# A change to a kernel

A Trainium2 kernel in raw Bass. Each change is traced through the code before it is run; then its result is given, and at the end why.

## The inputs

From the reference program:

~~~python
kernel_name = 'mk_perceiver_d2_seqx_r4_f9fba0'
~~~

The reference program's inputs, by name, type and shape:

~~~text
x: float32 [1, 256, 512]
ctx_2048: float32 [1, 4096, 512]
L0_xattn_Wq: float32 [512, 2048]
L0_xattn_Wk: float32 [512, 2048]
L0_xattn_Wv: float32 [512, 2048]
L0_xattn_Wo: float32 [2048, 512]
L0_attn_W_qkv: float32 [512, 1536]
L0_attn_W_out: float32 [512, 512]
L0_attn_b_out: float32 [512]
L0_ffn_W_up: float32 [512, 512]
L0_ffn_W_down: float32 [512, 512]
L0_ffn_W_gate: float32 [8, 512]
L0_ffn_W_expert: float32 [512, 512]
L1_xattn_W_qkv: float32 [1536, 512]
L1_xattn_W_o: float32 [512, 512]
L1_xattn_beta_q: float32 []
L1_xattn_beta_k: float32 []
L1_xattn_gate: float32 []
L1_xattn_log_tau: float32 []
L1_attn_W_qkv: float32 [512, 1536]
L1_attn_b_qkv: float32 [1536]
L1_attn_W_proj: float32 [512, 512]
L1_attn_b_proj: float32 [512]
L1_ffn_router_w: float32 [64, 512]
L1_ffn_w1: float32 [64, 192, 512]
L1_ffn_v1: float32 [64, 192, 512]
L1_ffn_w2: float32 [64, 192, 512]
~~~

## The kernel

This version passes the check below. Parts that the changes do not touch are left out, as marked.

~~~python
from contextlib import ExitStack
import numpy as np
import concourse.bass as bass
from concourse import mybir
F32 = mybir.dt.float32
F32R = mybir.dt.float32r
BF16 = mybir.dt.bfloat16
U32 = mybir.dt.uint32
ALU = mybir.AluOpType
ACT = mybir.ActivationFunctionType
AX = mybir.AxisListType
P = 128
T, D = 256, 512
TT, DT = T // P, D // P
# ... lines 15 to 17 left out
NCH = NKV // CH
CT = CH // P
XH, XHD = 16, 128
SH, SHD = 16, 32
NE0 = 8
CLIP = 54
E, TOPK, FF, CAP = 64, 8, 192, 64
PAIRS = E // 2
HT = 2 * FF // P
EPS = 1e-5
KB = 1024
WORK = 128 * KB
# ... lines 30 to 32 left out
def matmuls(e, dst, terms):
    for n, (lhs, rhs) in enumerate(terms):
        last = e.matmul(dst, lhs, rhs, start=(n == 0), stop=(n == len(terms) - 1))
    return last
def three_pass(pairs):
    return [t for (lh, ll), (rh, rl) in pairs for t in ((lh, rh), (ll, rh), (lh, rl))]
class Steps:
    def __init__(self, sem):
        self.sem, self.count = sem, 0
    def done(self, instruction):
        self.count += 1
        instruction.then_inc(self.sem, 1)
    def wait(self, e):
        e.wait_ge(self.sem, self.count)
def build(nc, a, out):
    ctx = ExitStack()
    with ctx:
        def sems(names):
            return [ctx.enter_context(nc.semaphore(n)) for n in names.split()]
        def sb(name, shape, dt=F32, scope=ctx):
            return scope.enter_context(nc.sbuf_tensor(name, shape, dt))
# ... lines 54 to 61 left out
        xT = sb("xT", [P, DT, T])
        ident = sb("ident", [P, P])
        ones_col = sb("ones_col", [P, 1])
        half = sb("half", [P, TT])
        stats = sb("stats", [P, TT, 6])
        meanvar = sb("meanvar", [P, TT, 2])
        vareps = sb("vareps", [P, TT])
        rstd = sb("rstd", [P, TT])
        small = sb("small", [P, 8])
        flags = sb("flags", [P, 8], mybir.dt.int32)
        banks = [ctx.enter_context(nc.psum_tensor(f"bank{i}", [P, 512], F32)) for i in range(6)]
        twin = ctx.enter_context(nc.psum_tensor("bank67", [P, 1024], F32))
        consts_set, = sems("consts_set")
        ln_var, ln_rstd, ln_xn, ln_turned, ln_xT, vector_step = sems("ln_var ln_rstd ln_xn ln_turned ln_xT vector_step")
        own = Steps(vector_step)
        IDENT_SET, ATT_SET, LOW_ONES, MASKS_SET, SLOTS_COUNTED, SLOTS_SET, H_ZEROED = 4, (8, 9), 10, 12, 15, 17, 18
        def gpsimd_constants(e):
            e.memset(ident[:], 0.0).then_inc(consts_set, 1)
            e.memset(ones_col[:], 1.0).then_inc(consts_set, 1)
            e.memset(half[:], -0.5).then_inc(consts_set, 1)
# ... lines 82 to 121 stand in the diff
        LATE = XH - HPQ
# ... lines 123 to 144 left out
        xn0, = place(WORK, ("xn0", [P, TT, D], F32))
# ... lines 146 to 159 left out
        o_moved, sum_folded, sum_ready, sum_inverted, y_projected, x_added = sems(
            "o_moved sum_folded sum_ready sum_inverted y_projected x_added")
        K_BANK, O_BANK, V_BANKS, Q_BANK, Y_BANKS = 0, 2, (1, 3), 4, (5, 4)
# ... lines 163 to 190 left out
        def wv_piece(g, c):
            if g == 0:
                return wv_first[:], wv_hi[:], wv_lo[:], wv_in, 16, 1
            half = v_out[:, 2 * (c % 2):2 * (c % 2) + 2].rearrange("p q l d -> p (q l d)")
# ... lines 195 to 270 left out
        def tensor_cross(e):
# ... lines 272 to 296 left out
            def scores(h, j):
                n = h * NCH + j
                hi, lo, _ = k_place(n)
# ... lines 300 to 344 left out
            def finish_head(h):
# ... lines 346 to 349 left out
                if h:
                    e.wait_ge(x_added, TT * h)
                e.wait_ge(q_split, min(h + 3, XH))
                for i in range(TT):
                    t = e.matmul(banks[Y_BANKS[i]][:], oT[:, i * P:(i + 1) * P], wqo_raw[:], start=True, stop=True)
                t.then_inc(y_projected, 1)
# ... lines 356 to 362 stand in the diff
                if j:
# ... lines 364 to 404 left out
        def scalar_cross(e):
# ... lines 406 to 410 left out
            def round_wv(g, c=0):
                raw, hi, _, sem, value, _ = wv_piece(g, c)
# ... lines 413 to 429 left out
            def round_k(h, j):
                n = h * NCH + j
                hi, _, b = k_place(n)
# ... lines 433 to 454 left out
            def round_e(h, j):
# ... lines 456 to 461 left out
                e.copy(e_place(n)[0][:], S[:, j * CT:(j + 1) * CT, :]).then_inc(e_rounded, 1)
            def round_v(u):
# ... lines 464 to 467 left out
                e.copy(place_of[:, :, 0, :].bitcast(F32R), banks[b][:].rearrange("p (q d) -> p q d", q=HPQ)).then_inc(v_rounded, 1)
            def move_o(h):
                e.wait_ge(weighed, NCH * (h + 1))
                if h:
                    e.wait_ge(y_projected, h)
# ... lines 473 to 479 stand in the diff
            store_scores(0, 0)
# ... lines 481 to 553 left out
        def vector_cross(e):
            def split_wk(h):
                e.wait_ge(wk_rounded, h + 1)
                e.tensor_tensor(wk_lo[:], wk_raw[:], wk_hi[:].bitcast(F32), ALU.subtract).then_inc(wk_split, 1)
            def split_wv(g, c=0):
                raw, hi, lo, _, _, count = wv_piece(g, c)
# ... lines 560 to 571 left out
            def split_k(h, j):
                n = h * NCH + j
                hi, lo, b = k_place(n)
# ... lines 575 to 599 left out
            def sum_e(h, j):
# ... lines 601 to 607 left out
                else:
                    for m, two in enumerate((Sj[:, 0:2], Sj[:, 2:4])):
                        e.wait_ge(e_summed, summed(h, j - 1) + m)
                        e.tensor_tensor(esum[:], esum[:], two, ALU.add).then_inc(e_summed, 1)
            def split_e(h, j):
                n = h * NCH + j
                Sj = S[:, j * CT:(j + 1) * CT, :]
                hi, lo = e_place(n)
                e.wait_ge(e_rounded, n + 1)
                e.tensor_tensor(lo[:], Sj, hi[:].bitcast(F32), ALU.subtract).then_inc(e_split, 1)
            def split_v(u):
                place_of, b = v_places(u)
                e.wait_ge(v_rounded, u + 1)
                e.tensor_tensor(place_of[:, :, 1, :].bitcast(F32R), banks[b][:].rearrange("p (q d) -> p q d", q=HPQ),
                                place_of[:, :, 0, :].bitcast(F32), ALU.subtract).then_inc(v_split, 1)
            def fold_sum(h):
# ... lines 624 to 626 left out
                e.tensor_reduce(esum_t[:], esum[:].rearrange("p a t -> p t a"), AX.X, ALU.add).then_inc(sum_folded, 1)
            def invert_sum(h):
                e.wait_ge(sum_ready, h + 1)
# ... lines 630 to 643 stand in the diff
            split_wv(0)
            keep_max(0, 0)
            for j in range(NCH):
                if j:
                    split_k(0, j)
                    if j == NCH - 1:
                        split_wk(1)
# ... lines 651 to 735 left out
            own.wait(e)
            shift(h, 0)
            shift(h, 1)
            for j in range(NCH):
                split_e(h, j)
                if j == 0:
                    invert_sum(h - 1)
                    add_head(h - 1)
# ... lines 744 to 750 stand in the diff
                buf, sem, _ = v_ring(n)
# ... lines 752 to 792 left out
        CROSS_DONE = TT * XH
# ... lines 794 to 802 left out
        att_mem = (att_memory("l0_"), att_memory("l1_"))
        w_gate, w_router = place(WORK + 82 * KB, ("w_gate", [P, DT, NE0], F32), ("w_router", [P, DT, E], F32))
# ... lines 805 to 807 left out
        att_w_in = sems("att_wq_in att_wk_in att_wv_in")
        att_wout_in, att_b_in = sems("att_wout_in att_b_in")
        ATT_B, ATT_W = (16, 64), (16, 48)
        qk_projected, qk_moved, av_projected, av_moved = sems("qk_projected qk_moved av_projected av_moved")
# ... lines 812 to 815 left out
        att_out, att_added = sems("att_out att_added")
        W_BANK = twin[:, D:2 * D]
        def row_bank(r):
            return banks[r % 3][:]
        def turned_bank(r):
# ... lines 821 to 826 stand in the diff
                e.memset(ones_bf[:], 1.0).then_inc(consts_set, 1)
                e.memset(ones_32[:], 1.0).then_inc(consts_set, 1)
                e.wait_ge(consts_set, IDENT_SET)
                e.tensor_copy(ident_bf[:], ident[:]).then_inc(consts_set, 1)
        def sync_attention(e, k):
            w, w_out, b_out, b_qk, b_v = att_mem[k][:5]
            tag = ("l0_", "l1_")[k]
            for n in range(3):
                if k == 0:
                    e.wait_ge(e_split, NH - NCH + 2 * n + 2)
                else:
                    e.wait_ge(att_w_in[n], 32)
                    e.wait_ge(p_turns, NCH * (n // 2 + 1))
                e.dma_start(w[:, n], a[tag + "wqkv"][:, :, n * D:(n + 1) * D]).then_inc(att_w_in[n], 16)
# ... lines 841 to 849 left out
        def tensor_attention(e, k):
            w, w_out, _, _, _, xn, qkT, v, q8, k8, v8, eT, _, _, _, _ = att_mem[k]
# ... lines 852 to 885 left out
            def weigh_group(f):
# ... lines 887 to 896 left out
                for part in range(2):
                    for kt in range(TT):
                        for r in range(SHG):
                            h = SHG * f + r
                            lhs = vs[:, kt, h * SHD:(h + 1) * SHD] if part == 0 else ones_32[:]
# ... lines 902 to 920 stand in the diff
            else:
                e.wait_ge(qk_moved, 4 * (k + 1))
            scores(0, (0, 1, 2))
            stay_awake(e, W_BANK, 4)
# ... lines 925 to 943 left out
        def att_mags(k):
            xn, eT = att_mem[k][5], att_mem[k][11]
            return eT[:, RING - 2:RING, :].rearrange("p a b -> p (a b)"), xn[:].rearrange("p i d -> p (i d)")
        def scalar_attention(e, k):
# ... lines 948 to 966 left out
            def move_maxima(f):
# ... lines 968 to 970 left out
                e.copy(negsT[:, f % 2, :], turned_bank(0)[:, 0:T]).then_inc(as_moved, 1)
            def raise_head(f, r):
# ... lines 973 to 977 left out
                if k == 0 and h == RING - 2:
# ... lines 979 to 986 stand in the diff
            if k == 0:
# ... lines 988 to 990 left out
            if k == 0:
                scale_to_e4m3(1)
                for i in range(TT):
                    e.wait_ge(av_projected, i + 1)
                    e.copy(v[:, i, :], banks[4 + i][:]).then_inc(av_moved, 1)
# ... lines 996 to 1001 left out
        def vector_attention(e, k):
            _, _, b_out, _, b_v, xn, qkT, v, q8, k8, v8, _, inv, mx, rest, sc = att_mem[k]
# ... lines 1004 to 1034 left out
            def split_maxima(f):
# ... lines 1036 to 1040 left out
                own.wait(e)
                own.done(e.scalar_tensor_tensor(rest[:], mx[:, f % 2], -1.0, parts[:, :, :, 0], ALU.mult, ALU.subtract))
                own.wait(e)
                own.done(e.tensor_copy(parts[:, :, :, 1], rest[:]))
                own.wait(e)
                e.tensor_tensor(parts[:, :, :, 2], rest[:], parts[:, :, :, 1], ALU.subtract).then_inc(as_negs, 1)
            def normalise(f):
                e.wait_ge(as_weighed, 4 * k + f + 1)
                own.done(e.reciprocal(inv[:], W_BANK[:, T:2 * T]))
                own.wait(e)
# ... lines 1051 to 1061 stand in the diff
                largest(1)
                scales(1)
                own.done(e.tensor_tensor(sc[:, 9:10], sc[:, 3:4], sc[:, 4:5], ALU.mult))
                own.wait(e)
                own.done(e.tensor_scalar(sc[:, 9:10], sc[:, 9:10], A_SCALE, None, ALU.mult))
                round_to_e4m3(1, k8[:])
                largest(2)
            else:
                e.wait_ge(att_b_in, ATT_B[1])
                for i in range(TT):
                    e.wait_ge(av_projected, TT * k + i + 1)
                    e.tensor_tensor(v[:, i, :], banks[4 + i][:], b_v[:], ALU.add).then_inc(av_moved, 1)
# ... lines 1074 to 1077 left out
            if k == 0:
                scales(2)
                own.wait(e)
# ... lines 1081 to 1089 left out
            normalise(2)
            normalise(3)
# ... lines 1092 to 1102 stand in the diff
                e.wait_ge(mag_found, n + 1)
                e.partition_all_reduce(sc[:, n:n + 1], sc[:, 10 + n:11 + n], P, bass.bass_isa.ReduceOp.max).then_inc(mag_max, 1)
        w_up, w_down, w_exp, _, hT, xn3, g3 = place(
            WORK, ("w_up", [P, DT, D], F32), ("w_down", [P, DT, D], F32), ("w_exp", [P, DT, D], F32),
            ("gap_wout", [P, DT * D + 2 * D + 8], F32),
            ("hT", [P, DT, T], F32), ("xn3", [P, TT, D], F32), ("g3", [P, 64], F32))
        landed = {"w_up": (wk_in, 16 * XH + 16), "w_down": (wv_in, 16 * 2 * QUADS), "w_exp": (wqo_in, 16 * len(qo_order) + 16),
                  "w_gate": (x_in, 32), "w_q4": (att_w_in[0], 32), "w_o4": (att_w_in[1], 32), "scalars": (att_w_in[2], 32),
                  "router": (x_in, 48)}
        up_ready, up_moved, gate_ready, gate_best, gate_neg, gate_raised = sems(
            "up_ready up_moved gate_ready gate_best gate_neg gate_raised")
        exp_ready, exp_added, down_ready, ffn_added = sems("exp_ready exp_added down_ready ffn_added")
        def sync_ffn(e):
            e.wait_ge(av_projected, TT)
            e.dma_start(w_up[:], a["w_up"]).then_inc(wk_in, 16)
# ... lines 1118 to 1125 stand in the diff
                t = matmuls(e, banks[f // 2][:, f % 2 * T:(f % 2 + 1) * T],
# ... lines 1127 to 1164 stand in the diff
                e.wait_ge(gate_best, i + 1)
                e.tensor_scalar(g3[:, o + 8:o + 9], g3[:, o:o + 1], -1.0, None, ALU.mult).then_inc(gate_neg, 1)
                e.wait_ge(gate_raised, i + 1)
                own.done(e.reciprocal(g3[:, o + 13:o + 14], g3[:, o + 12:o + 13]))
                own.wait(e)
# ... lines 1170 to 1181 stand in the diff
            ("w_q4", [P, DT, D], F32), ("xn4", [P, TT, D], F32), ("av", [P, TT, D], F32))
        whole, = place(WORK + 4 * (TT * NKV + NKV + TT * CH + DT * D + 2 * DT * T + 64), ("whole", [P, NKV], F32))
# ... lines 1184 to 1186 left out
        coef_raised, coef_ready, q4_projected, q4_rounded, q4_split = sems(
            "coef_raised coef_ready q4_projected q4_rounded q4_split")
# ... lines 1189 to 1192 left out
        p_raised, p_kept, p_inverted, p_turns, p_moved = sems("p_raised p_kept p_inverted p_turns p_moved")
        m_weighed, av_ready, av_turned, av_back, m_out, mem_added = sems("m_weighed av_ready av_turned av_back m_out mem_added")
# ... lines 1195 to 1201 left out
        def col4(lo, hi=None):
            return sc4[:, lo:(hi or lo + 1)]
        def best(i, lo, hi=None):
            return sc4[:, 16 + 16 * i + lo:16 + 16 * i + (hi or lo + 1)]
        def strided(n):
            first = n // BPC * CH + n % BPC
            return slice(first, n // BPC * CH + CH, BPC)
        def quarter(n):
# ... lines 1210 to 1215 stand in the diff
            e.wait_ge(att_added, TT)
            e.dma_start(w_q4[:], a["w_q4"]).then_inc(att_w_in[0], 16)
            e.dma_start(w_o4[:], a["w_o4"]).then_inc(att_w_in[1], 16)
            e.dma_start(col4(0, 4), a["scalars"].partition_broadcast(P)).then_inc(att_w_in[2], 16)
# ... lines 1220 to 1222 left out
        def tensor_memory(e):
            def score_tile(i):
                tok = slice(i * P, (i + 1) * P)
                for j in range(NCH):
# ... lines 1227 to 1232 stand in the diff
            def turn(i, n):
                s = i * NCH + n
                e.wait_ge(p_kept, QUARTERS * i + n // CPQ + 1)
                if s >= 2:
                    e.wait_ge(p_moved, s - 1)
                for c in range(CT):
                    t = e.transpose(banks[s % 2][:, c * P:(c + 1) * P], S1[:, i, n * CH + c * P:n * CH + (c + 1) * P], ident[:])
                t.then_inc(p_turns, 1)
            def weigh_chunk(i, n):
                e.wait_ge(p_moved, i * NCH + n + 1)
# ... lines 1243 to 1250 left out
            def turn_av(i):
                e.wait_ge(av_ready, i + 1)
                for c in range(DT):
                    t = e.transpose(av_bank(i)[:, c * P:(c + 1) * P], av[:, i, c * P:(c + 1) * P], ident[:])
                t.then_inc(av_turned, 1)
# ... lines 1256 to 1285 stand in the diff
                e.wait_ge(m_scored, n + 1)
                if n == 0:
                    e.wait_ge(coef_ready, 1)
                e.activation(S1[:, i, chunk(j)], banks[score4_bank(n)][:], ACT.Copy, scale=col4(12)).then_inc(m_stored, 1)
# ... lines 1290 to 1295 left out
            def move_back(i, n):
# ... lines 1297 to 1300 left out
                e.copy(pT[:, CT * n:CT * (n + 1), i * P:(i + 1) * P],
                       banks[s % 2][:].rearrange("p (c t) -> p c t", c=CT)).then_inc(p_moved, 1)
# ... lines 1303 to 1317 stand in the diff
                    exponentials4(0, j - 1)
# ... lines 1319 to 1322 left out
            for n in range(NCH):
# ... lines 1324 to 1333 stand in the diff
                    t.then_inc(m_kept, 1)
# ... lines 1335 to 1349 left out
            def best_of_tile(i):
                e.wait_ge(m_kept, NCH * (i + 1))
                own.done(e.tensor_reduce(best(i, 10), cand[:, i, :].rearrange("p (n k) -> p n k", k=8)[:, :, 7], AX.X, ALU.max))
                for r in range(ROUNDS):
                    own.wait(e)
                    own.done(e.max(best(i, 0, 8), cand[:, i, :]))
                    own.wait(e)
                    if r == 0:
                        e.tensor_scalar(best(i, 8), best(i, 0), -1.0, None, ALU.mult).then_inc(best_max, 1)
                        e.wait_ge(best_max, i + 1)
                    if r < ROUNDS - 1:
                        own.done(e.match_replace(cand[:, i, :], best(i, 0, 8), cand[:, i, :], -3.0e38))
                own.done(e.tensor_copy(best(i, 13), best(i, LAST)))
                e.tensor_tensor(best(i, 11), best(i, 10), best(i, LAST), ALU.is_gt).then_inc(over_found, 1)
                e.wait_ge(over_all, i + 1)
                own.wait(e)
                own.done(e.tensor_copy(flags[0:1, i:i + 1], best(i, 12)[0:1, :]))
                own.wait(e)
                full_threshold(i)
                e.tensor_copy(best(i, 9), best(i, 13)).then_inc(threshold_set, 1)
                e.wait_ge(threshold_set, i + 1)
            def mask_tile(i):
                for n in range(QUARTERS):
                    e.wait_ge(p_raised, QUARTERS * i + n + 1)
                    e.scalar_tensor_tensor(S1[:, i, quarter(n)], S1[:, i, quarter(n)], best(i, 9), ex4[:, quarter(n)], ALU.is_ge, ALU.mult,
                                           accum_out=sums4[:, i, n:n + 1]).then_inc(p_kept, 1)
                e.wait_ge(p_kept, QUARTERS * (i + 1))
                own.done(e.tensor_reduce(best(i, 14), sums4[:, i, :], AX.X, ALU.add))
                own.wait(e)
                e.reciprocal(best(i, 15), best(i, 14)).then_inc(p_inverted, 1)
            def av_tile(i):
                e.wait_ge(m_weighed, i + 1)
# ... lines 1382 to 1390 stand in the diff
            own.done(e.reciprocal(col4(7), col4(6)))
            own.wait(e)
            own.done(e.tensor_scalar(col4(8), col4(7), -1.0, 1.0, ALU.mult, ALU.add))
            own.wait(e)
            own.done(e.tensor_tensor(col4(9), col4(8), col4(1), ALU.mult))
            own.wait(e)
            own.done(e.scalar_tensor_tensor(col4(10), col4(7), col4(0), col4(9), ALU.mult, ALU.add))
            own.wait(e)
            own.done(e.tensor_scalar(col4(11), col4(10), float(D) ** -0.5, None, ALU.mult))
# ... lines 1400 to 1415 stand in the diff
                e.partition_all_reduce(best(i, 12), best(i, 11), P, bass.bass_isa.ReduceOp.max).then_inc(over_all, 1)
# ... lines 1417 to 1436 left out
        xn_rounded, xn_split, routed, logits_moved, route_best, route_raised, route_masked = sems(
# ... lines 1438 to 1447 left out
        def route(i, lo, hi=None):
# ... lines 1449 to 1487 left out
        def tensor_moe(e):
# ... lines 1489 to 1532 left out
            def down(p):
                w2 = ring[p % N_RING]
                e.wait_ge(hid_moved, p + 1)
                if p >= 2:
                    e.wait_ge(y_split, p - 1)
                for s, rows in enumerate(halves):
                    e.matmul(banks[Y_BANK[p % 2]][rows], hidT[:, p % 2, rows], w2[:, W2 + s * D:W2 + (s + 1) * D], start=True, stop=False)
                e.matmul(banks[Y_BANK[p % 2]][:], hidT[:, p % 2, P:2 * P], w2[:, W2 + 2 * D:], start=False, stop=True).then_inc(hid_down, 1)
            def spread_out(p):
                e.wait_ge(y_split, p + 1)
                e.wait_ge(selT_made, p + 1)
                for i in range(TT):
                    for part in (y_hi, y_lo):
# ... lines 1546 to 1556 stand in the diff
            e.wait_ge(route_masked, 1)
            e.matmul(banks[0][:, 0:E], low[:], mask[:, 0, :], start=True, stop=True)
            matmuls(e, banks[0][:, E:2 * E], [(ones_m[:], mask[:, 0, :]), (low[:], mask[:, 1, :])]).then_inc(ranked, 1)
            stay_awake(e, GATHER_B, 7)
# ... lines 1561 to 1581 left out
        def scalar_moe(e):
            def move_xg(g, c):
# ... lines 1584 to 1586 left out
                e.copy(xg[:, g % 2, c, :], gather_bank(g, c)).then_inc(xg_moved, 1)
            def round_y(p):
                e.wait_ge(hid_down, p + 1)
# ... lines 1590 to 1599 stand in the diff
            for c in range(DT):
# ... lines 1601 to 1612 left out
        def vector_moe(e):
# ... lines 1614 to 1638 left out
            def make_hid(p):
# ... lines 1640 to 1648 left out
                e.scalar_tensor_tensor(h[:, p % 2, 0:P], up_b[:, FF:FF + P], gs[:, g % 2, n:n + 1], sa[:, p % 2, 0:P],
                                       ALU.mult, ALU.mult).then_inc(hid_made, 1)
                for s, rows in enumerate(halves):
                    e.scalar_tensor_tensor(h[rows, p % 2, P + s * REST:P + (s + 1) * REST], up_b[rows, FF + P:2 * FF],
                                           gs[rows, g % 2, n:n + 1], sa[rows, p % 2, P:FF], ALU.mult, ALU.mult).then_inc(hid_made, 1)
# ... lines 1654 to 1658 left out
            def split_y(p):
                e.wait_ge(y_rounded, p + 1)
# ... lines 1661 to 1673 stand in the diff
                e.tensor_scalar(route(i, 0), route(i, 8), -1.0, None, ALU.mult).then_inc(route_best, 1)
            own.wait(e)
# ... lines 1676 to 1678 left out
            e.scalar_tensor_tensor(slot[:].rearrange("p i n -> p (i n)"), banks[0][:, 0:TT * E], 1.0,
                                   mask[:].rearrange("p i n -> p (i n)"), ALU.add, ALU.mult).then_inc(slot_made, 1)
# ... lines 1681 to 1684 left out
            e.tensor_copy(slotT[:], TURN_B[0:E, 0:T]).then_inc(slot_moved, 1)
            for i in range(TT):
# ... lines 1687 to 1689 left out
                own.wait(e)
# ... lines 1691 to 1783 left out
        "w_exp": width_tiles(i["L0_ffn_W_expert"]), "w_gate": width_tiles(i["L0_ffn_W_gate"].T),
        "w_q4": width_tiles(i["L1_xattn_W_qkv"][:D].T), "w_o4": width_tiles(i["L1_xattn_W_o"].T),
# ... lines 1786 to 1801 left out
~~~

## The check

Each version is built for the chip and then run in the instruction-level simulator with its race detector on. The run must end, and the outputs must be finite and agree with the reference within bounds. A version can fail by a data race, a semaphore race, a deadlock, NaN or inf, wrong values, a read of memory that it has not written, or a refusal by the build. The simulator fills memory that was never written with NaN and refuses most reads of bytes that still belong to an earlier tile. The race detector takes semaphore waits and drains, with what follows from them, as order. Queue order serves between TensorE's matmuls and transposes, except in the row-tile case below; on another engine it does not order a compute instruction's write after an earlier compute instruction's read, whatever the distance. It also counts as data races, when nothing orders them, two engines on one PSUM bank and 32-partition quadrant, reads included; two matmuls from different row tiles of one tiling mode into one bank and quadrant; and two Pool instructions in which different Q7 cores both read or both write the same 16 partitions, the cores being counted from each operand's start partition. A wait on an engine's compute instruction covers its earlier compute instructions. Most reads of SBUF or PSUM bytes last written under another tensor's name are refused, padding included.

## Change 1, to the kernel above

~~~diff
--- before.py
+++ after.py
@@ -82,40 +82,32 @@
             e.wait_ge(consts_set, 1)
             e.affine_select(out=ident[:], in_=ident[:], compare_op=ALU.not_equal, fill=1.0, base=0,
                             pattern=[[-1, P]], channel_multiplier=1).then_inc(consts_set, 1)
-        def vector_norm(e, n, xn, meanwhile=None):
-            for i in range(TT):
-                own.done(e.bn_stats(stats[:, i, :], x[:, i, :]))
+        def norm_stats(e, n, i):
+            own.done(e.bn_stats(stats[:, i, :], x[:, i, :]))
             own.wait(e)
-            for i in range(TT):
-                own.done(e.bn_aggr(meanvar[:, i, :], stats[:, i, :]))
+            own.done(e.bn_aggr(meanvar[:, i, :], stats[:, i, :]))
             own.wait(e)
-            e.tensor_scalar(vareps[:], meanvar[:, :, 1], EPS, None, ALU.add).then_inc(ln_var, 1)
-            if meanwhile:
-                meanwhile()
-            e.wait_ge(ln_rstd, n + 1)
-            for i in range(TT):
-                e.tensor_scalar(xn[:, i, :], x[:, i, :], meanvar[:, i, 0:1], rstd[:, i:i + 1],
-                                ALU.subtract, ALU.mult).then_inc(ln_xn, 1)
+            e.tensor_scalar(vareps[:, i:i + 1], meanvar[:, i, 1:2], EPS, None, ALU.add).then_inc(ln_var, 1)
+        def norm_apply(e, n, i, xn):
+            e.wait_ge(ln_rstd, TT * n + i + 1)
+            e.tensor_scalar(xn[:, i, :], x[:, i, :], meanvar[:, i, 0:1], rstd[:, i:i + 1], ALU.subtract, ALU.mult).then_inc(ln_xn, 1)
         def gpsimd_norm(e, n):
             if n == 0:
                 e.wait_ge(consts_set, 3)
-            e.wait_ge(ln_var, n + 1)
-            e.tensor_tensor(rstd[:], vareps[:], half[:], ALU.pow).then_inc(ln_rstd, 1)
+            for i in range(TT):
+                e.wait_ge(ln_var, TT * n + i + 1)
+                e.tensor_tensor(rstd[:, i:i + 1], vareps[:, i:i + 1], half[:, i:i + 1], ALU.pow).then_inc(ln_rstd, 1)
         def stay_awake(e, bank, count):
             for _ in range(count):
                 e.matmul(bank[:, 0:P], ident[:], ident[:], start=True, stop=True)
-        def tensor_norm(e, n, xn):
-            stay_awake(e, banks[0], (20, 20, 14, 14, 14, 14)[n])
-            for i in range(TT):
-                e.wait_ge(ln_xn, TT * n + i + 1)
-                for c in range(DT):
-                    t = e.transpose(banks[i][:, c * P:(c + 1) * P], xn[:, i, c * P:(c + 1) * P], ident[:])
-                t.then_inc(ln_turned, 1)
-            stay_awake(e, banks[3], 2)
-        def scalar_norm(e, n):
-            for i in range(TT):
-                e.wait_ge(ln_turned, TT * n + i + 1)
-                e.copy(xT[:, :, i * P:(i + 1) * P], banks[i][:].rearrange("p (c t) -> p c t", c=4)).then_inc(ln_xT, 1)
+        def norm_turn(e, n, i, xn, bank):
+            e.wait_ge(ln_xn, TT * n + i + 1)
+            for c in range(DT):
+                t = e.transpose(bank[:, c * P:(c + 1) * P], xn[:, i, c * P:(c + 1) * P], ident[:])
+            t.then_inc(ln_turned, 1)
+        def norm_move(e, n, i, bank):
+            e.wait_ge(ln_turned, TT * n + i + 1)
+            e.copy(xT[:, :, i * P:(i + 1) * P], bank.rearrange("p (c t) -> p c t", c=4)).then_inc(ln_xT, 1)
         HPQ = 4
         QW = HPQ * XHD
         QUADS = XH // HPQ
@@ -356,7 +348,10 @@
                 if h == XH - 1:
                     columns_of_sums(h, slice(0, 1))
             e.wait_ge(consts_set, IDENT_SET)
-            tensor_norm(e, 0, xn0)
+            stay_awake(e, banks[0], 20)
+            for i in range(TT):
+                norm_turn(e, 0, i, xn0, banks[i])
+            stay_awake(e, banks[3], 2)
             project_q(0)
             for j in range(NCH):
                 project_k(0, j)
@@ -473,7 +468,8 @@
                 e.copy(oT[:], banks[O_BANK][:, 0:T]).then_inc(o_moved, 1)
             round_wk(0)
             round_ctx(0)
-            scalar_norm(e, 0)
+            for i in range(TT):
+                norm_move(e, 0, i, banks[i][:])
             round_q(0)
             round_k(0, 0)
             round_wv(0)
@@ -630,14 +626,20 @@
                 if h:
                     e.wait_ge(x_added, TT * h)
                 e.reciprocal(small[:, 0:TT], banks[O_BANK][:, T:T + TT]).then_inc(sum_inverted, 1)
-            def add_head(h):
+            def add_tile(h, i):
                 e.wait_ge(y_projected, h + 1)
                 e.wait_ge(sum_inverted, h + 1)
+                e.scalar_tensor_tensor(x[:, i, :], banks[Y_BANKS[i]][:], small[:, i:i + 1], x[:, i, :],
+                                       ALU.mult, ALU.add).then_inc(x_added, 1)
+            def add_head(h):
                 for i in range(TT):
-                    e.scalar_tensor_tensor(x[:, i, :], banks[Y_BANKS[i]][:], small[:, i:i + 1], x[:, i, :],
-                                           ALU.mult, ALU.add).then_inc(x_added, 1)
+                    add_tile(h, i)
             e.wait_ge(x_in, 16)
-            vector_norm(e, 0, xn0, lambda: split_wk(0))
+            for i in range(TT):
+                norm_stats(e, 0, i)
+            split_wk(0)
+            for i in range(TT):
+                norm_apply(e, 0, i, xn0)
             split_ctx(0)
             split_q(0)
             split_k(0, 0)
@@ -744,7 +746,13 @@
                 if j + 2 < NCH:
                     shift(h, j + 2)
             invert_sum(h)
-            add_head(h)
+            xn1 = att_mem[0][5]
+            for i in range(TT):
+                add_tile(h, i)
+                e.wait_ge(x_added, TT * h + i + 1)
+                norm_stats(e, 1, i)
+            for i in range(TT):
+                norm_apply(e, 1, i, xn1)
         def gpsimd_cross(e):
             def load_v(n):
                 h, j = divmod(n, NCH)
@@ -821,6 +829,20 @@
             return banks[3 + r][:] if r < 3 else twin[:, 0:D]
         def head_rows(r):
             return slice(SHD * r, SHD * (r + 1))
+        def project_qk(e, k, features, lo, hi):
+            w = att_mem[k][0]
+            for f in features:
+                if f % 4 == 0:
+                    e.wait_ge(att_w_in[f // 4], ATT_W[k])
+                t = matmuls(e, banks[f // 2][:, f % 2 * T + lo:f % 2 * T + hi],
+                            [(w[:, f // 4, c, f % 4 * P:(f % 4 + 1) * P], xT[:, c, lo:hi]) for c in range(DT)])
+                if f % 2 and hi == T:
+                    t.then_inc(qk_projected, 1)
+        def project_values(e, k, i):
+            w = att_mem[k][0]
+            e.wait_ge(att_w_in[2], ATT_W[k])
+            e.wait_ge(ln_xT, TT * (1 if k == 0 else 4) + i + 1)
+            matmuls(e, banks[4 + i][:], [(xT[:, c, i * P:(i + 1) * P], w[:, 2, c, :]) for c in range(DT)]).then_inc(av_projected, 1)
         def gpsimd_attention(e, k):
             e.memset(negs[:], 0.0).then_inc(consts_set, 1)
             if k == 0:
@@ -902,19 +924,21 @@
                             t = e.matmul(W_BANK[head_rows(r), part * T:(part + 1) * T], lhs, eT[:, h % RING, kt * T:(kt + 1) * T],
                                          start=(kt == 0), stop=(kt == TT - 1))
                 t.then_inc(as_weighed, 1)
-            n_norm = 1 if k == 0 else 4
-            tensor_norm(e, n_norm, xn)
-            e.wait_ge(ln_xT, TT * (n_norm + 1))
-            for f in range(8):
-                if f % 4 == 0:
-                    e.wait_ge(att_w_in[f // 4], ATT_W[k])
-                t = matmuls(e, banks[f // 2][:, f % 2 * T:(f % 2 + 1) * T],
-                            [(w[:, f // 4, c, f % 4 * P:(f % 4 + 1) * P], xT[:, c, :]) for c in range(DT)])
-                if f % 2:
-                    t.then_inc(qk_projected, 1)
-            e.wait_ge(att_w_in[2], ATT_W[k])
-            for i in range(TT):
-                matmuls(e, banks[4 + i][:], [(xT[:, c, i * P:(i + 1) * P], w[:, 2, c, :]) for c in range(DT)]).then_inc(av_projected, 1)
+            if k == 0:
+                stay_awake(e, banks[0], 12)
+                norm_turn(e, 1, 0, xn, banks[0])
+                stay_awake(e, banks[3], 2)
+                project_values(e, k, 0)
+                norm_turn(e, 1, 1, xn, banks[1])
+                e.wait_ge(ln_xT, TT * 2)
+                project_qk(e, k, range(8), 0, T)
+                project_values(e, k, 1)
+            else:
+                norm_turn(e, 4, 1, xn, av_bank(1))
+                stay_awake(e, av_bank(1), 2)
+                e.wait_ge(ln_xT, TT * 5)
+                project_qk(e, k, range(8), P, T)
+                project_values(e, k, 1)
             e.wait_ge(consts_set, ATT_SET[k])
             if k == 0:
                 e.wait_ge(quant_done, 2)
@@ -979,8 +1003,11 @@
                     e.wait_ge(quant_done, 3)
                 e.activation(eT[:, h % RING, :], turned_bank(r), ACT.Exp,
                              scale=sc[:, 9:10] if k == 0 else A_SCALE).then_inc(as_raised, 1)
-            scalar_norm(e, 1 if k == 0 else 4)
-            if k == 1:
+            if k == 0:
+                for i in range(TT):
+                    norm_move(e, 1, i, banks[i][:])
+            else:
+                norm_move(e, 4, 1, av_bank(1))
                 e.wait_ge(att_b_in, ATT_B[1])
             for f in (1, 3):
                 move_qk(f)
@@ -1051,11 +1078,6 @@
                 e.scalar_tensor_tensor(xT[:, f, :], W_BANK[:, 0:T], sc[:, 5:6] if k == 0 else 1.0, inv[:],
                                        ALU.mult, ALU.mult).then_inc(ao_moved, 1)
             if k == 0:
-                e.wait_ge(x_added, CROSS_DONE)
-            else:
-                e.wait_ge(mem_added, TT)
-            vector_norm(e, 1 if k == 0 else 4, xn)
-            if k == 0:
                 largest(0)
                 scales(0)
                 round_to_e4m3(0, q8[:])
@@ -1092,11 +1114,16 @@
             if k == 0:
                 e.wait_ge(att_b_in, ATT_B[0])
             for i in range(TT):
+                own.done(e.tensor_tensor(x[:, i, :], x[:, i, :], b_out[:], ALU.add))
+            own.wait(e)
+            n_norm, xn_next = ((2, xn3), (5, xn6))[k]
+            for i in range(TT):
                 n = TT * k + i
-                own.done(e.tensor_tensor(x[:, i, :], x[:, i, :], b_out[:], ALU.add))
                 e.wait_ge(att_out, n + 1)
-                own.wait(e)
                 e.tensor_tensor(x[:, i, :], banks[2 + i][:], x[:, i, :], ALU.add).then_inc(att_added, 1)
+                e.wait_ge(att_added, n + 1)
+                norm_stats(e, n_norm, i)
+                norm_apply(e, n_norm, i, xn_next)
         def gpsimd_quantise(e):
             sc = att_mem[0][-1]
             for n in range(3):
@@ -1118,8 +1145,28 @@
             e.dma_start(w_down[:], a["w_down"]).then_inc(wv_in, 16)
             e.dma_start(w_exp[:], a["w_exp"]).then_inc(wqo_in, 16)
             e.dma_start(w_gate[:], a["w_gate"]).then_inc(x_in, 16)
+        EXP_BANKS = (5, 3)
         def tensor_ffn(e):
-            tensor_norm(e, 2, xn3)
+            def gate(i):
+                e.wait_ge(*landed["w_gate"])
+                if i:
+                    e.wait_ge(gate_best, i)
+                matmuls(e, banks[2][:, 0:NE0], [(xT[:, c, i * P:(i + 1) * P], w_gate[:, c, :]) for c in range(DT)]).then_inc(gate_ready, 1)
+            def expert(i):
+                e.wait_ge(*landed["w_exp"])
+                matmuls(e, banks[EXP_BANKS[i]][:], [(xT[:, c, i * P:(i + 1) * P], w_exp[:, c, :]) for c in range(DT)]).then_inc(exp_ready, 1)
+            def down(i):
+                e.wait_ge(*landed["w_down"])
+                if i:
+                    e.wait_ge(ffn_added, i)
+                matmuls(e, banks[4][:], [(hT[:, c, i * P:(i + 1) * P], w_down[:, c, :]) for c in range(DT)]).then_inc(down_ready, 1)
+            norm_turn(e, 2, 0, xn3, banks[0])
+            stay_awake(e, banks[4], 2)
+            e.wait_ge(ln_xT, TT * 2 + 1)
+            gate(0)
+            expert(0)
+            norm_turn(e, 2, 1, xn3, banks[1])
+            stay_awake(e, banks[4], 2)
             e.wait_ge(ln_xT, TT * 3)
             e.wait_ge(*landed["w_up"])
             for f in range(DT):
@@ -1127,38 +1174,26 @@
                             [(w_up[:, c, f * P:(f + 1) * P], xT[:, c, :]) for c in range(DT)])
                 if f % 2:
                     t.then_inc(up_ready, 1)
-            for i in range(TT):
-                tok = slice(i * P, (i + 1) * P)
-                if i == 0:
-                    e.wait_ge(*landed["w_gate"])
-                else:
-                    e.wait_ge(gate_best, i)
-                matmuls(e, banks[2][:, 0:NE0], [(xT[:, c, tok], w_gate[:, c, :]) for c in range(DT)]).then_inc(gate_ready, 1)
-                if i == 0:
-                    e.wait_ge(*landed["w_exp"])
-                else:
-                    e.wait_ge(exp_added, i)
-                matmuls(e, banks[3][:], [(xT[:, c, tok], w_exp[:, c, :]) for c in range(DT)]).then_inc(exp_ready, 1)
-                if i == 0:
-                    e.wait_ge(up_moved, DT // 2)
-                    e.wait_ge(*landed["w_down"])
-                else:
-                    e.wait_ge(ffn_added, i)
-                matmuls(e, banks[4][:], [(hT[:, c, tok], w_down[:, c, :]) for c in range(DT)]).then_inc(down_ready, 1)
+            gate(1)
+            e.wait_ge(up_moved, DT // 2)
+            down(0)
+            expert(1)
+            down(1)
         def scalar_ffn(e):
-            scalar_norm(e, 2)
-            for f in range(1, DT, 2):
-                e.wait_ge(up_ready, f // 2 + 1)
-                e.activation(hT[:, f - 1:f + 1, :].rearrange("p a t -> p (a t)"), banks[f // 2][:], ACT.Relu).then_inc(up_moved, 1)
-            for i in range(TT):
+            def weights(i):
                 o = 32 * i
                 e.wait_ge(gate_neg, i + 1)
                 e.activation(g3[:, o + 10:o + 12], g3[:, o:o + 2], ACT.Exp, bias=g3[:, o + 8:o + 9],
                              accum_out=g3[:, o + 12:o + 13]).then_inc(gate_raised, 1)
+            norm_move(e, 2, 0, banks[0][:])
+            norm_move(e, 2, 1, banks[1][:])
+            weights(0)
+            for f in range(1, DT, 2):
+                e.wait_ge(up_ready, f // 2 + 1)
+                e.activation(hT[:, f - 1:f + 1, :].rearrange("p a t -> p (a t)"), banks[f // 2][:], ACT.Relu).then_inc(up_moved, 1)
+            weights(1)
         def vector_ffn(e):
-            e.wait_ge(att_added, TT)
-            vector_norm(e, 2, xn3)
-            for i in range(TT):
+            def weights(i):
                 o = 32 * i
                 e.wait_ge(gate_ready, i + 1)
                 e.max(g3[:, o:o + 8], banks[2][:, 0:NE0]).then_inc(gate_best, 1)
@@ -1170,12 +1205,26 @@
                 own.done(e.tensor_scalar(g3[:, o + 14:o + 16], g3[:, o + 10:o + 12], g3[:, o + 13:o + 14], None, ALU.mult))
                 own.wait(e)
                 own.done(e.tensor_reduce(g3[:, o + 16:o + 17], g3[:, o + 14:o + 16], AX.X, ALU.add))
+                own.wait(e)
+            def add_expert(i):
                 e.wait_ge(exp_ready, i + 1)
-                own.wait(e)
-                e.scalar_tensor_tensor(x[:, i, :], banks[3][:], g3[:, o + 16:o + 17], x[:, i, :], ALU.mult, ALU.add).then_inc(exp_added, 1)
+                e.scalar_tensor_tensor(x[:, i, :], banks[EXP_BANKS[i]][:], g3[:, 32 * i + 16:32 * i + 17], x[:, i, :],
+                                       ALU.mult, ALU.add).then_inc(exp_added, 1)
+            def add_shared(i):
                 e.wait_ge(down_ready, i + 1)
                 e.wait_ge(exp_added, i + 1)
                 e.tensor_tensor(x[:, i, :], banks[4][:], x[:, i, :], ALU.add).then_inc(ffn_added, 1)
+                e.wait_ge(ffn_added, i + 1)
+                norm_stats(e, 3, i)
+            weights(0)
+            add_expert(0)
+            weights(1)
+            add_shared(0)
+            norm_apply(e, 3, 0, xn4)
+            add_expert(1)
+            add_shared(1)
+            find_coefficient(e)
+            norm_apply(e, 3, 1, xn4)
         S1, ex4, cand, w_o4, qT_hi, qT_lo, sc4, w_q4, xn4, av = place(
             WORK, ("S1", [P, TT, NKV], F32), ("ex4", [P, NKV], F32), ("cand", [P, TT, CH], F32), ("w_o4", [P, DT, D], F32),
             ("qT_hi", [P, DT, T], F32R), ("qT_lo", [P, DT, T], F32R), ("sc4", [P, 64], F32),
@@ -1210,6 +1259,8 @@
             return slice(n * NKV // QUARTERS, (n + 1) * NKV // QUARTERS)
         def score4_bank(n):
             return 2 + n % 4
+        def q4_bank(f):
+            return twin[:, f * T:(f + 1) * T]
         def av_bank(i):
             return twin[:, i * D:(i + 1) * D]
         def sync_memory(e):
@@ -1227,6 +1278,10 @@
                     n = i * NCH + j
                     if n >= 4:
                         e.wait_ge(m_stored, n - 3)
+                    if n == 2:
+                        project_q4(1)
+                    if n == NCH:
+                        e.wait_ge(q4_split, TT)
                     matmuls(e, banks[score4_bank(n)][:], three_pass([
                         ((qT_hi[:, c, tok], qT_lo[:, c, tok]), (cT_hi[:, j, c, :], cT_lo[:, j, c, :])) for c in range(DT)
                     ])).then_inc(m_scored, 1)
@@ -1256,30 +1311,40 @@
             def project_out(i):
                 e.wait_ge(av_back, i + 1)
                 e.wait_ge(*landed["w_o4"])
-                matmuls(e, banks[2 + i][:], [(xT[:, c, i * P:(i + 1) * P], w_o4[:, c, :]) for c in range(DT)]).then_inc(m_out, 1)
-            tensor_norm(e, 3, xn4)
-            e.wait_ge(ln_xT, TT * 4)
-            e.wait_ge(*landed["w_q4"])
-            for f in range(DT):
-                t = matmuls(e, banks[f // 2][:, f % 2 * T:(f % 2 + 1) * T],
-                            [(w_q4[:, c, f * P:(f + 1) * P], xT[:, c, :]) for c in range(DT)])
-                if f % 2:
-                    t.then_inc(q4_projected, 1)
-            stay_awake(e, banks[score4_bank(0)], 5)
-            e.wait_ge(q4_split, DT // 2)
+                matmuls(e, banks[4 + i][:], [(xT[:, c, i * P:(i + 1) * P], w_o4[:, c, :]) for c in range(DT)]).then_inc(m_out, 1)
+            def project_q4(i):
+                tok = slice(i * P, (i + 1) * P)
+                e.wait_ge(*landed["w_q4"])
+                e.wait_ge(ln_xT, TT * 3 + i + 1)
+                for f in range(DT):
+                    t = matmuls(e, q4_bank(f)[:, tok], [(w_q4[:, c, f * P:(f + 1) * P], xT[:, c, tok]) for c in range(DT)])
+                t.then_inc(q4_projected, 1)
+            norm_turn(e, 3, 0, xn4, banks[0])
+            stay_awake(e, banks[0], 2)
+            project_q4(0)
+            norm_turn(e, 3, 1, xn4, banks[1])
+            stay_awake(e, banks[score4_bank(0)], 4)
+            e.wait_ge(q4_split, 1)
             score_tile(0)
             score_tile(1)
             for s in range(TT * NCH + 1):
                 if s < TT * NCH:
                     turn(*divmod(s, NCH))
+                if s == TT * NCH:
+                    norm_turn(e, 4, 0, att_mem[1][5], av_bank(0))
                 if s:
                     weigh_chunk(*divmod(s - 1, NCH))
                 if s == NCH + 2:
                     turn_av(0)
                 if s == NCH + 4:
                     project_out(0)
+            e.wait_ge(ln_xT, TT * 4 + 1)
+            e.wait_ge(p_moved, TT * NCH)
+            project_qk(e, 1, range(4), 0, P)
             turn_av(1)
+            project_qk(e, 1, range(4, 8), 0, P)
             project_out(1)
+            project_values(e, 1, 0)
         def scalar_memory(e):
             def store(i, j):
                 n = i * NCH + j
@@ -1303,15 +1368,20 @@
             def av_tile(i):
                 e.wait_ge(av_turned, i + 1)
                 e.copy(xT[:, :, i * P:(i + 1) * P], av_bank(i).rearrange("p (c t) -> p c t", c=DT)).then_inc(av_back, 1)
-            scalar_norm(e, 3)
+            def round_q4(i):
+                tok = slice(i * P, (i + 1) * P)
+                e.wait_ge(q4_projected, i + 1)
+                e.copy(qT_hi[:, :, tok], twin[:].rearrange("p (f t) -> p f t", f=DT)[:, :, tok]).then_inc(q4_rounded, 1)
             e.wait_ge(*landed["scalars"])
             e.activation(col4(4), col4(2), ACT.Exp, scale=-1.0).then_inc(coef_raised, 1)
             e.activation(col4(5), col4(3), ACT.Exp).then_inc(coef_raised, 1)
-            for f in range(1, DT, 2):
-                e.wait_ge(q4_projected, f // 2 + 1)
-                e.copy(qT_hi[:, f - 1:f + 1, :].rearrange("p a t -> p (a t)"), banks[f // 2][:]).then_inc(q4_rounded, 1)
+            norm_move(e, 3, 0, banks[0][:])
+            round_q4(0)
+            norm_move(e, 3, 1, banks[1][:])
             for j in range(NCH):
                 store(0, j)
+                if j == 1:
+                    round_q4(1)
             for j in range(NCH):
                 store(1, j)
                 if 1 <= j <= QUARTERS:
@@ -1324,10 +1394,18 @@
                 move_back(1, n)
                 if n == 2:
                     av_tile(0)
+            norm_move(e, 4, 0, av_bank(0))
             av_tile(1)
         def vector_memory(e):
+            def split_q4(i):
+                tok = slice(i * P, (i + 1) * P)
+                e.wait_ge(q4_rounded, i + 1)
+                e.tensor_tensor(qT_lo[:, :, tok], twin[:].rearrange("p (f t) -> p f t", f=DT)[:, :, tok], qT_hi[:, :, tok].bitcast(F32),
+                                ALU.subtract).then_inc(q4_split, 1)
             def keep_best(i):
                 for j in range(NCH):
+                    if i == 0 and j == 1:
+                        split_q4(1)
                     e.wait_ge(m_stored, i * NCH + j + 1)
                     for n in range(j * BPC, (j + 1) * BPC):
                         t = e.max(cand[:, i, 8 * n:8 * n + 8], S1[:, i, strided(n)])
@@ -1382,9 +1460,18 @@
                 e.wait_ge(p_inverted, i + 1)
                 e.tensor_scalar(av[:, i, :], banks[4 + i][:], best(i, 15), None, ALU.mult).then_inc(av_ready, 1)
                 e.wait_ge(m_out, i + 1)
-                e.tensor_tensor(x[:, i, :], banks[2 + i][:], x[:, i, :], ALU.add).then_inc(mem_added, 1)
-            e.wait_ge(ffn_added, TT)
-            vector_norm(e, 3, xn4)
+                e.tensor_tensor(x[:, i, :], banks[4 + i][:], x[:, i, :], ALU.add).then_inc(mem_added, 1)
+                e.wait_ge(mem_added, i + 1)
+                norm_stats(e, 4, i)
+                norm_apply(e, 4, i, att_mem[1][5])
+            split_q4(0)
+            for i in range(TT):
+                keep_best(i)
+                best_of_tile(i)
+                mask_tile(i)
+            for i in range(TT):
+                av_tile(i)
+        def find_coefficient(e):
             e.wait_ge(coef_raised, 1)
             own.done(e.tensor_scalar(col4(6), col4(4), 1.0, None, ALU.add))
             own.wait(e)
@@ -1400,16 +1487,6 @@
             own.wait(e)
             e.wait_ge(coef_raised, 2)
             e.tensor_tensor(col4(12), col4(11), col4(5), ALU.mult).then_inc(coef_ready, 1)
-            for f in range(1, DT, 2):
-                e.wait_ge(q4_rounded, f // 2 + 1)
-                e.tensor_tensor(qT_lo[:, f - 1:f + 1, :].rearrange("p a t -> p (a t)"), banks[f // 2][:],
-                                qT_hi[:, f - 1:f + 1, :].rearrange("p a t -> p (a t)").bitcast(F32), ALU.subtract).then_inc(q4_split, 1)
-            for i in range(TT):
-                keep_best(i)
-                best_of_tile(i)
-                mask_tile(i)
-            for i in range(TT):
-                av_tile(i)
         def gpsimd_memory(e):
             for i in range(TT):
                 e.wait_ge(over_found, i + 1)
@@ -1546,11 +1623,13 @@
                         t = e.matmul(banks[OUT_BANKS[i]][:], selT[:, p % 2, i * P:(i + 1) * P], part[:, p % 2, :],
                                      start=(p == 0 and part is y_hi), stop=(p == PAIRS - 1 and part is y_lo))
                 t.then_inc(spread, 1)
-            tensor_norm(e, 5, xn6)
-            e.wait_ge(ln_xT, TT * 6)
             e.wait_ge(*landed["router"])
             for i in range(TT):
-                matmuls(e, banks[2][:, i * E:(i + 1) * E],
+                stay_awake(e, banks[i], 2 + 8 * i)
+                norm_turn(e, 5, i, xn6, banks[i])
+                stay_awake(e, banks[4], 2)
+                e.wait_ge(ln_xT, TT * 5 + i + 1)
+                matmuls(e, banks[2 + i][:, 0:E],
                         [(xT[:, c, i * P:(i + 1) * P], w_router[:, c, :]) for c in range(DT)]).then_inc(routed, 1)
             e.wait_ge(consts_set, MASKS_SET)
             stay_awake(e, banks[0], 5)
@@ -1590,10 +1669,13 @@
                 if p >= 2:
                     e.wait_ge(spread, p - 1)
                 e.copy(y_hi[:, p % 2, :], banks[Y_BANK[p % 2]][:]).then_inc(y_rounded, 1)
-            scalar_norm(e, 5)
-            e.copy(xn_hi[:], xn6[:]).then_inc(xn_rounded, 1)
-            e.wait_ge(routed, TT)
-            e.copy(logit[:].rearrange("p i n -> p (i n)"), banks[2][:, 0:TT * E]).then_inc(logits_moved, 1)
+            for i in range(TT):
+                norm_move(e, 5, i, banks[i][:])
+                e.wait_ge(routed, i + 1)
+                e.copy(logit[:, i, :], banks[2 + i][:, 0:E]).then_inc(logits_moved, 1)
+                if i == 0:
+                    e.wait_ge(ln_xn, TT * 6)
+                    e.copy(xn_hi[:], xn6[:]).then_inc(xn_rounded, 1)
             for i in range(TT):
                 e.wait_ge(route_best, i + 1)
                 e.activation(raised6[:, i, :], logit[:, i, :], ACT.Exp, bias=route(i, 0)).then_inc(route_raised, 1)
@@ -1661,13 +1743,12 @@
                 if p >= 2:
                     e.wait_ge(spread, p - 1)
                 e.tensor_tensor(y_lo[:, p % 2, :], banks[Y_BANK[p % 2]][:], y_hi[:, p % 2, :].bitcast(F32), ALU.subtract).then_inc(y_split, 1)
-            e.wait_ge(att_added, 2 * TT)
-            vector_norm(e, 5, xn6)
-            e.wait_ge(xn_rounded, 1)
-            e.tensor_tensor(xn_lo[:], xn6[:], xn_hi[:].bitcast(F32), ALU.subtract).then_inc(xn_split, 1)
-            e.wait_ge(logits_moved, 1)
-            for i in range(TT):
+            for i in range(TT):
+                e.wait_ge(logits_moved, i + 1)
                 own.done(e.max(route(i, 8, 16), logit[:, i, :]))
+                if i == 0:
+                    e.wait_ge(xn_rounded, 1)
+                    e.tensor_tensor(xn_lo[:], xn6[:], xn_hi[:].bitcast(F32), ALU.subtract).then_inc(xn_split, 1)
             own.wait(e)
             for i in range(TT):
                 own.done(e.match_replace(left[:, i, :], route(i, 8, 16), logit[:, i, :], -3.0e38))
~~~

### Trace

**Step 1. Hunks in order.**
- Norm helpers: split per tile into `norm_stats`, `norm_apply`, `norm_turn`, `norm_move`. They touch `stats`, `meanvar`, `vareps`, `rstd`, `ln_*` and a caller-chosen bank.
- Tensor, scalar and vector cross: norm 0 is written out. `add_tile` and norm 1 move to the end of the cross phase.
- `project_qk` and `project_values`: new, on banks 0-3 and 4-5.
- Attention: k=0 interleaves norm 1 with projections. k=1 keeps only tile 1, through `av_bank(1)`. Norms 2 and 5 move into the output addition.
- FFN: gate, expert and down are reordered, `EXP_BANKS = (5, 3)`. Norm 3 and `find_coefficient` are placed there.
- Memory: `q4_bank` lies in `twin`, per-token q4 work. `project_out` goes to banks 4+i. Norm 4 tile 0 goes through `av_bank(0)`.
- MoE: per-tile norm 5, router banks 2+i, `logits_moved` per tile.

**Step 2. Norm helpers on the vector engine.** Does `bn_aggr` overwrite `meanvar[:, i]` while an earlier `norm_apply` still reads it? `own.done(e.bn_stats(...))` followed by `own.wait(e)` waits on a later vector instruction, and that covers the earlier apply. `vareps[:, i:i+1]` was read by the Pool `pow` of the previous norm, and `norm_apply` waited for that through `ln_rstd`. `ln_var` and `ln_rstd` rise by 2 per norm. For n=3, tile 0 waits 7 and tile 1 waits 8. The removed `n + 1` thresholds are replaced consistently.

**Step 3. Cross end and attention 0.** The last head reads bank 5 for i=0 and bank 4 for i=1. Both applies of norm 1 follow both `add_tile` calls. `project_values(e, 0, 0)` writes bank 4 after `ln_xT` >= 3, which needs `ln_xn` >= 3, and that follows the read of bank 4. `norm_turn(1, 0)` uses bank 0, and the dummy matmuls after it use bank 3, a different bank. `project_qk` writes banks 0 and 1 only after `e.wait_ge(ln_xT, TT * 2)`, so both moves are over. `sync_ffn` waits `av_projected` >= 2, and the second value projection is still the last reader of `w`.

**Step 4. Norm 2 and the FFN.** `norm_turn(2, 0)` writes bank 0 and `stay_awake(e, banks[4], 2)` writes bank 4, so the move out of bank 0 is undisturbed. The gate uses bank 2, whose last reader was the tile 0 output addition; `ln_xT` >= 5 follows it. Could the chain jam? Tensor order is gate 0, expert 0, up, gate 1, down 0, expert 1, down 1. Vector order is weights 0, expert 0, weights 1, shared 0, expert 1, shared 1. Gate 1 needs `gate_best` 1, and down 1 needs `ffn_added` 1; both come earlier on the vector engine. `find_coefficient` waits for `coef_raised`. Scalar raises it at the head of the memory phase after `weights(1)`, which needs `gate_neg` 2, already given. No cycle appears.

**Step 5. Norm 3 at the head of `tensor_memory`.** The lines are:
`norm_turn(e, 3, 0, xn4, banks[0])`
`stay_awake(e, banks[0], 2)`
`project_q4(0)`.
The four transposes fill bank 0, columns 0-511. The last one raises `ln_turned` to 7. Next, `stay_awake` issues two matmuls to `bank[:, 0:P]`, that is bank 0, columns 0-127, with `start=True`. On scalar, `norm_move(e, 3, 0, banks[0][:])` waits `ln_turned` >= TT*3+1 = 7, then reads all 512 columns of bank 0.

Does anything hold the dummy matmuls until that read ends? `stay_awake` contains no wait. The first wait on `ln_xT` is in `project_q4(0)`, `e.wait_ge(ln_xT, TT * 3 + i + 1)`, and it stands after the two matmuls. Does anything hold the scalar read until they finish? The increment belongs to the transpose before them, and a wait on it covers earlier ones only. Both directions are unordered. The bytes also overlap: columns 0-127 hold the c=0 transpose, which the identity product would replace. The Trainium skill, on its PSUM page, says a TensorE write and a ScalarE read in one bank and quadrant at once is a collision, which semaphores must prevent.

**Step 6. Same pattern elsewhere.** In attention 1, `norm_turn(e, 4, 1, xn, av_bank(1))` is followed by `stay_awake(e, av_bank(1), 2)`, before `e.wait_ge(ln_xT, TT * 5)`. Scalar reads `av_bank(1)` after `ln_turned` 10. This is the same unordered pair in bank 7. In the MoE, `stay_awake(e, banks[i], 2 + 8 * i)` stands before its turn and bank 4 is used after it, so that place is not a repeat.

**Step 7. q4 through `twin`.** `project_q4(1)` is issued at n=2. It writes token columns 128-255 of each f, in the two banks that hold tile 0. Are tile 0's readers done? Before `score_tile(0)` tensor waits `q4_split` >= 1, and that subtraction follows `q4_rounded` 1. `start=True` clears bits, not data, and tile 0 groups are complete. For tile 1 scores, `e.wait_ge(q4_split, TT)` stands at n == NCH.

**Step 8. Norm 4 inside the memory phase.** `norm_turn(4, 0)` stands at s = 2*NCH, and `project_out(0)` at s = NCH+4. If NCH were 4, the turn would come first and jam. The k=0 attention load waits `NH - NCH + 2 * n + 2`, at n=2 NH-NCH+6. If NH is the total of `e_split`, NCH is at least 6, so the output projection comes first. The defining line is left out. `project_out(i)` on bank 4+i waits `av_back`, which follows `av_ready`, the vector read of that bank. `project_qk(1, 0-3)` on banks 0 and 1 waits `p_moved` 2*NCH. `project_values(1, 0)` on bank 4 follows `ln_xT` 9, hence after `mem_added` 1. Whether `att_mem[1][5]` overlaps live bytes depends on lines left out.

**Step 9. MoE router.** Router tile i writes bank 2+i and scalar reads it after `routed` >= i+1. The `xn_hi` copy waits `ln_xn` >= 12, so both `xn6` tiles exist.

**Step 10. Weighing.** The earliest fault, present on every schedule, is the dummy-matmul pair on bank 0 against scalar's `norm_move(3, 0)`. The bank 7 pair follows it. Damaged values could result, but the missing order should be reported first. No build refusal or certain deadlock was found ahead of it. The forecast is a data race in PSUM.

Verdict before the run: it fails with a data race (chance of passing: 4 in 100).

### Result

The version failed with a data race.

~~~text
PsumBankConflict: PSUM bank conflict (core 0): Activation READ(bank0) and the earlier PE WRITE(bank0) both use PSUM bank 0, partitions 0-31, and nothing orders them: the earlier instruction is PE instruction #6736 and engine Activation is only synchronized with PE instructions through #6734.
Prior Instruction I-7805 :  PE Matmult out=[dt.float32@bank0_set:[[512, 128], [1, 128]]] in=[dt.float32@ident_set:[[128, 128], [1, 128]], dt.float32@ident_set:[[128, 128], [1, 128]]] start_tensor_calc=True stop_tensor_calc=True tile_size=(128, 128) tile_position=(0, 0) 
Current Instruction I-15621 : ACT TensorCopy wait:S[ln_turned]>=7 out=[dt.float32@xT_set:[[1024, 128], [256, 4], [1, 128]]] in=[dt.float32@bank0_set:[[512, 128], [1, 512]]]  update:S[ln_xT]++1
~~~

## Trying a fix

Step 5 found this fault. PE #6736 is the second of the two dummy matmuls on bank 0, #6734 the last transpose behind `ln_turned` 7, and I-15621 the copy in `norm_move(e, 3, 0, banks[0][:])`. Step 6's bank 7 pair is the same slip and needs a resting bank too.

~~~diff
--- before.py
+++ after.py
@@ -936,5 +936,5 @@
             else:
                 norm_turn(e, 4, 1, xn, av_bank(1))
-                stay_awake(e, av_bank(1), 2)
+                stay_awake(e, av_bank(0), 2)
                 e.wait_ge(ln_xT, TT * 5)
                 project_qk(e, k, range(8), P, T)
@@ -1321,5 +1321,5 @@
                 t.then_inc(q4_projected, 1)
             norm_turn(e, 3, 0, xn4, banks[0])
-            stay_awake(e, banks[0], 2)
+            stay_awake(e, banks[1], 2)
             project_q4(0)
             norm_turn(e, 3, 1, xn4, banks[1])
~~~

Bank 1 was last read by the second Relu, which tensor awaited through `up_moved`, and it is rewritten only by later transposes. `av_bank(0)` was last read by `norm_move(e, 4, 0, av_bank(0))`, awaited through `ln_xT` >= 9. No count or space changes. What remains is a fault hidden behind this one, likely in left-out placements such as the early writes of `xn4`, `xn6` or `att_mem[1][5]`; the printed bank uses and waits look sound. Chance of passing: 77 in 100.

The patched version passed the check.

The run confirms that moving the fillers ends the reported race; the patched version was not run on a chip. The patch cures the fault with no wait added and keeps both fillers and the overlap. The bank 7 hunk was not tested alone. The first try's forecast says bank 1 is "rewritten only by later transposes": `norm_turn(e, 3, 1, xn4, banks[1])` comes next, but the matmuls of `project_qk` write it later too.

## Why change 1 failed

The deciding rule is the check's: a wait on an engine's compute instruction covers its earlier compute instructions, not later ones. Before the change, `tensor_norm` ended in `stay_awake(e, banks[3], 2)`, while the transposes lay in `banks[i]`, so its closing fillers missed the banks being moved out.

A chip could be harmed too (not run). The Trainium skill's PSUM page says that two engines on one bank and quadrant at once raise an error and give wrong data. Dummies that land before the read would also put an identity product over the first transposed block.

The trace in hindsight. Step 5 decided it, with the missing order in both directions. Step 6's bank 7 pair lacks order by the same rule, since its fillers stand before `e.wait_ge(ln_xT, TT * 5)`; no message names it, and the patched version no longer has it. Step 8 rested on left-out lines: that NCH is at least 6 assumed NH is the total of `e_split`, and the overlap of `att_mem[1][5]` stayed open. The patched version keeps that order and placement, so within the simulator neither doubt causes a failure.

To carry over. When filler matmuls are placed after a transpose whose last instruction carries the semaphore increment, check that they write a bank other than the one the woken engine is about to read, or that they stand behind a wait for that read. The bank chosen instead must have no access by another engine that is unordered against the fillers, and must hold nothing still needed in the columns that they write and no accumulation group still open.
